# A change to a kernel

A Trainium2 kernel in raw Bass. Each change is traced through the code before it is run; then its result is given, and at the end why.

## The inputs

The reference program's inputs, by name, type and shape:

~~~text
x: float32 [16, 128, 256]
ctx_2048: float32 [16, 128, 256]
mask_BxSxS2_ff0: float32 [16, 128, 128]
g_xattn: float32 [4]
g_ffn: float32 [4]
L0_xattn_Wq: float32 [512, 256]
L0_xattn_Wk: float32 [256, 64]
L0_xattn_Wv: float32 [256, 64]
L0_xattn_Wsk: float32 [256, 64]
L0_xattn_Wsv: float32 [256, 64]
L0_xattn_Wo: float32 [256, 256]
L0_ffn_router_w: float32 [8, 256]
L0_ffn_w1: float32 [8, 256, 128]
L0_ffn_w2: float32 [8, 256, 128]
L0_ffn_w3: float32 [8, 128, 256]
L1_xattn_gamma: float32 []
L1_ffn_gate_w: float32 [8, 256]
L1_ffn_expert_w: float32 [8, 256, 256]
L1_ffn_expert_b: float32 [8, 256]
L2_xattn_wq: float32 [256, 256]
L2_xattn_bq: float32 [256]
L2_xattn_wk: float32 [256, 256]
L2_xattn_bk: float32 [256]
L2_xattn_wv: float32 [256, 256]
L2_xattn_bv: float32 [256]
L2_xattn_wo: float32 [256, 256]
L2_xattn_bo: float32 [256]
L2_ffn_factors: float32 [8, 256, 256]
L2_ffn_bias: float32 [256]
L3_ffn_w12: float32 [8, 256, 256]
L3_ffn_w3: float32 [8, 256, 128]
L3_ffn_router_w: float32 [8, 256]
L3_ffn_expert_bias: float32 [8]
L3_ffn_sw1: float32 [1024, 256]
L3_ffn_sw2: float32 [1024, 256]
L3_ffn_sw3: float32 [256, 1024]
~~~

## The kernel

This version passes the check below. Parts that the changes do not touch are left out, as marked.

~~~python
import numpy as np
from contextlib import ExitStack
import concourse.bass as bass
from concourse import mybir
F32 = mybir.dt.float32
BF16 = mybir.dt.bfloat16
F32R = mybir.dt.float32r
U32 = mybir.dt.uint32
I32 = mybir.dt.int32
ALU = mybir.AluOpType
ACT = mybir.ActivationFunctionType
AX = mybir.AxisListType
NB = 16
T = 128
C = 256
NC = C // 128
# ... lines 17 to 20 left out
NQB = T // QB
# ... lines 22 to 34 left out
TOP_E = 8
# ... lines 36 to 40 left out
    def __init__(self, sem, per, credit=0, base=0):
        self.sem, self.per, self.credit = sem, per, base + credit
        self.given = credit
    def at(self, item, k):
        return item * self.per + (k + self.credit)
def bass_program(nc, a, out, n_stages=8):
    ctx = ExitStack()
    with ctx:
        def sb(name, shape, dt=F32):
            return ctx.enter_context(nc.sbuf_tensor(name, shape, dt))
# ... lines 51 to 55 left out
        def bank(n, k=1):
            return psum[:, 512 * n:512 * (n + k)]
# ... lines 58 to 72 left out
        xn = sb("xn", [128, 2, 2, C])
        xnT = sb("xnT", [128, 2, NC, 2 * T])
        zero_ready = sem("zero_ready")
        waited = sem("waited")
# ... lines 77 to 93 left out
        ctxT = sb("ctxT", [128, 2, NC, T])
# ... lines 95 to 107 left out
        o_n = sb("o_n", [128, NQB, 64])
        oT0 = sb("oT0", [128, NC, T])
# ... lines 110 to 127 left out
        half = sb("half", [128, 2, 9])
# ... lines 129 to 172 left out
        qpad = sb("qpad", [128, 16, 32])
# ... lines 174 to 186 left out
        def over(at, name, shape, dt=F32):
# ... lines 188 to 206 left out
        w7_raw = [w7_raw01[:, 0], w7_raw01[:, 1], w7_raw2[:], PT[:, 4096:4096 + W7C]]
        with nc.sbuf_tensor("q_parts", [128, 2, H0, R0], BF16) as q_parts:
# ... lines 209 to 220 stand in the diff
        cwp = over(pad_at, "cwp", [128, 2, 2, 9, TOP_E], BF16)
        cwr = over(pad_at + 576, "cwr", [128, 2, TOP_E])
# ... lines 223 to 313 left out
        LN = [("stats", 1, 0), ("mv", 1, 0), ("veps", 1, 0), ("rstd", 1, 0), ("xn", 1, 0)]
        stage_flags(0, [
            ("ctx_loaded0", 16, 0), ("ctx_loaded1", 16, 0),
            ("stats", 1, 0), ("mv", 1, 0), ("veps", 1, 0), ("rstd", 1, 0), ("xn", 1, 0), ("xnT_psum", 1, 0), ("xnT", 1, 0),
            ("qkv_psum", 1, 0), ("qkv", 2, 0), ("qparts", 4, 0), ("kparts", 4, 0), ("placed", len(VALUE_ROWS), 0),
            ("kT_psum", 1, 0), ("qT_psum", 2, 0), ("qkT", 3, 0),
            ("sq", 5, 0), ("mx", 5, 0), ("mparts", 4, 0), ("mxT_psum", 1, 0), ("mxT", 1, 0),
# ... lines 321 to 341 left out
        count_psum, table_ready, zeroed = sem("count_psum"), sem("table_ready"), sem("zeroed")
# ... lines 343 to 354 left out
        tile_flags7 = ["xT_psum", "xT", "qT_psum", "q_psum", "k_psum", "pvc", "pvT", "mxT_psum", "oT", "oT_psum", "on"]
        stage_flags(2, LN + [("parts", 4, 0), ("q_stored0", 16, 0), ("q_stored1", 16, 0), ("v_loaded0", 16, 0), ("v_loaded1", 16, 0), ("v", 1, 0),
                             ("sq", 4, 0), ("mx", 4, 0), ("mparts", 4, 0), ("mxT_psum", 1, 0), ("mxT", 2, 0), ("st", 8, 0), ("p", 8, 0),
# ... lines 358 to 361 left out
        EARLY_CTX = ("ctx_loaded0", "ctx_loaded1", "rows_loaded0", "rows_loaded1")
        stage_flags("early", [(n, 16, 0) for n in EARLY_CTX] + [("k_psum", 1, 0), ("qkv", 1, 0)])
        stage_flags(4, LN + [("msk_loaded0", 16, 0), ("msk_loaded1", 16, 0), ("msk", 2, 0), ("quant", 3, 0), ("xq", 2, 0), ("xT_psum", 1, 0), ("xT", 1, 0), ("q_psum", 1, 0),
                             ("qdve", 2, 0), ("qT_psum", 1, 0), ("qT", 1, 0), ("sq", 2, 0), ("mx", 2, 0), ("p", 4, 0), ("st", 2, 0), ("mxT", 2, 0), ("v", 1, 0),
                             ("pv", 1, 0), ("pvc", 1, 0), ("pvT", 1, 0), ("rden", 1, 0), ("on", 1, 0),
                             ("oquant", 5, 0), ("oT_psum", 1, 0), ("oT", 1, 0), ("y", 1, 0), ("fin", 2, 0)])
        kv_psum, kv_copied = f["early", "k_psum"], f["early", "qkv"]
        kv_stored = [sem("kv_stored0"), sem("kv_stored1")]
        ctx_in = [f["early", n] for n in EARLY_CTX]
# ... lines 371 to 374 left out
        class TileLoop:
            def __init__(self, st, base, names, weights, buffers):
# ... lines 377 to 379 left out
                self.wh, self.wl = weights
# ... lines 381 to 397 left out
        def s0_sp_first(sp):
            for b in range(2):
                sp.dma_start(ctxT[:, b], a["ctxT"][:, b]).then_inc(f[0, f"ctx_loaded{b}"].sem, 16)
        def s0_sp(sp):
# ... lines 402 to 435 stand in the diff
            sl = 2 + t % 2
            dve.wait_ge(x_done.sem, t + 1)
# ... lines 438 to 482 left out
        def front_places(pe, q):
# ... lines 484 to 487 left out
            if q > 0:
                nc.tensor.matmul(o.rearrange("p (u e) -> p u e", u=2), onesb[:], earlier[:].unsqueeze(1).to_broadcast([128, 2, TOP_E]), start=True, stop=False, skip_group_check=True)
            nc.tensor.matmul(o, tri[:], two, start=(q == 0), stop=False, skip_group_check=True)
            nc.tensor.matmul(o[:, 8:16], onesb[:], hot2[:, 2 * q], start=False, stop=True, skip_group_check=True).then_inc(place_psum.sem, 1)
        def front_route(dve, q, k, gate):
# ... lines 493 to 511 left out
            elif k == 4:
                o = V.tensor_tensor(hot, bc(iota8[:].unsqueeze(1).unsqueeze(1), both), bc(idf[:].unsqueeze(3), both), ALU.is_equal)
# ... lines 514 to 522 left out
            elif k == 7:
                dve.wait_ge(place_psum.sem, place_psum.at(q, 1))
                o = V.tensor_tensor(place[:], bank(0)[:, 272:288].rearrange("p (u e) -> p u e", u=2), bc(region0.unsqueeze(1), [128, 2, TOP_E]), ALU.add)
            elif k == 8:
                o = V.tensor_tensor(ohs[:], hot, bc(place[:].unsqueeze(2), both), ALU.mult)
# ... lines 528 to 531 left out
            elif k == 11:
                dve.wait_ge(th_ready.sem, th_ready.at(q, 1))
                o = V.tensor_scalar(wk_all[:, 2 * q:2 * q + 2, 0:1], th[:, :, 0:1], half[:, 1, gate:gate + 1], half[:, 0, gate:gate + 1], ALU.mult, ALU.add)
            elif k == 12:
                o = V.tensor_scalar(wk_all[:, 2 * q:2 * q + 2, 1:2], th[:, :, 0:1], half[:, 0, gate:gate + 1], half[:, 0, gate:gate + 1], ALU.mult, ALU.add)
# ... lines 537 to 543 stand in the diff
                                        in_=xn1[:, t % 4], in_offset=None).then_inc(scattered[t % 4], 16)
        def front_count(dve):
            q = NB // 2
# ... lines 547 to 553 left out
        def front_table(dve, k, counts, base):
# ... lines 555 to 570 left out
            elif k == 5:
                o = V.tensor_tensor(tcmp[:, 0], bc(iota_t.unsqueeze(2), one), bc(upto[0:1].unsqueeze(1), one), ALU.is_ge)
            elif k == 6:
                o = V.tensor_tensor(tcmp[:, 1], tcmp[:, 0], bc(n_tiles[0:1, 2].unsqueeze(1), one), ALU.mult)
# ... lines 575 to 599 left out
        def unit_high(act, e):
            if e == 0:
                act.wait_ge(w_loaded[1], 16 * W13_PIECES)
# ... lines 603 to 647 left out
        def ln_apply(s, dve, b, i4, out_):
            F = lambda n: f[s, n]
            dve.wait_ge(F("rstd").sem, F("rstd").at(b, 1))
            nc.vector.tensor_scalar(out_, x[:, b], mv[:, i4, 0:1], rstd[:, i4], ALU.subtract, ALU.mult).then_inc(F("xn").sem, 1)
# ... lines 652 to 678 left out
        def pipeline(eng, first, body, last, ahead=1, n_items=NB):
# ... lines 680 to 684 left out
                    body(i * 2 + u, i * 2 + (u + 1), i * 2 + (u + 1 + ahead), (u + 1) % 2, i + (1 + u + ahead) // 2, i + (1 + u) // 2)
            for b in range(2 * loops + 1, n_items):
                n = b + ahead if b + ahead < n_items else None
# ... lines 688 to 694 stand in the diff
        def among(b):
            return not isinstance(b, int) or 0 <= b < NB
        def s0_dve(dve):
            F = lambda n: f[0, n]
            V = nc.vector
            def wait(n, b, k):
                dve.wait_ge(F(n).sem, F(n).at(b, k))
# ... lines 702 to 706 left out
            def q_high(n, s):
                wait("qkv", n, 2)
                V.tensor_copy(qp(s, 0, 3), q_view(s).unsqueeze(2).to_broadcast([128, H0, 3, D0])).then_inc(F("qparts").sem, 1)
            def q_rest(n, s):
                wait("qparts", n, 1)
                V.tensor_tensor(rv, q_view(s), qp(s, 0, 1).rearrange("p h o d -> p h (o d)"), ALU.subtract).then_inc(F("qparts").sem, 1)
            def q_low(n, s):
                wait("qparts", n, 2)
                V.tensor_copy(qp(s, 1, 2), rv.unsqueeze(2).to_broadcast([128, H0, 2, D0])).then_inc(F("qparts").sem, 1)
                wait("qparts", n, 3)
                V.tensor_tensor(qp(s, 5, 1).rearrange("p h o d -> p h (o d)"), rv, qp(s, 1, 1).rearrange("p h o d -> p h (o d)"), ALU.subtract).then_inc(F("qparts").sem, 1)
            def normalise(p):
# ... lines 719 to 722 left out
                V.tensor_tensor(o_n[:].rearrange("p q h -> p (q h)").rearrange("p (m u d) -> p m u d", u=2, d=D0),
                                pv[:, :, 0:16].rearrange("p m (u d) -> p m u d", u=2),
                                rden[:, 0:32].rearrange("p (m u) -> p m u", u=2).unsqueeze(3).to_broadcast([128, 16, 2, D0]), ALU.mult).then_inc(F("on").sem, 1)
# ... lines 726 to 728 left out
            def maxima(b, k):
                fill = SCORE_FILLS[k]
                w, m, u0 = QUERY_WINDOWS[fill[0][0]][1], len(fill), 4 * fill[0][0] + fill[0][1]
                wait("sq", b, k + 1)
                src = bank(4, 2).rearrange("p (e c) -> p e c", e=2)[:, :, 0:m * w].rearrange("p e (j w) -> p e j w", w=w)
                V.tensor_reduce(mx0[:, u0:u0 + m].rearrange("p j e -> p e j"), src, axis=AX.X, op=ALU.max, negate=True).then_inc(F("mx").sem, 1)
            def split_maxima(b):
                wait("mx", b, 5)
                split3(V, dve, mx0[:].rearrange("p (q j) e -> p q e j", j=4), lambda r: mxp0[:, :, :, 4 * r:4 * r + 4],
                       mxr0[:].rearrange("p (q e j) -> p q e j", e=2, j=4), F("mparts"), b)
            def body(i, s, half_i):
# ... lines 740 to 744 left out
                if among(b):
                    maxima(b, 0)
# ... lines 747 to 750 left out
                if among(b):
                    maxima(b, 1)
# ... lines 753 to 761 left out
                if among(b):
                    maxima(b, 2)
# ... lines 764 to 769 left out
                if among(m):
                    ln_apply(0, dve, m, s, xn[:, s, 0])
                if even:
                    steps(t // 2 - 1, (11,))
                if among(b):
                    maxima(b, 3)
# ... lines 776 to 790 left out
                if among(b):
                    maxima(b, 4)
# ... lines 793 to 806 left out
        def s0_act(act):
            F = lambda n: f[0, n]
            A = nc.scalar
            def wait(n, b, k):
                act.wait_ge(F(n).sem, F(n).at(b, k))
# ... lines 812 to 817 left out
            def body(i, s, half_i):
# ... lines 819 to 832 left out
                if among(pp):
                    wait("oT_psum", pp, 1)
                    A.copy(oT0[:], bank(2)[:, C:2 * C].rearrange("p (c t) -> p c t", c=NC)).then_inc(F("oT").sem, 1)
# ... lines 836 to 862 left out
                if among(m):
                    wait("qkv_psum", m, 1)
                    A.activation(q_f[:, s], bank(0)[:, 128:384], ACT.Copy, scale=float(D0) ** -0.5).then_inc(F("qkv").sem, 1)
                    if among(b):
                        wait("placed", b, len(VALUE_ROWS))
                    A.copy(kv_f[:, s], bank(0).rearrange("p (c k) -> p c k", c=4)[:, 0:4:3, :]).then_inc(F("qkv").sem, 1)
            s0_turns(act, body)
        def s0_pe(pe):
            F = lambda n: f[0, n]
            MM = nc.tensor.matmul
            def wait(n, b, k):
                pe.wait_ge(F(n).sem, F(n).at(b, k))
            def known(b, k=0):
                return not isinstance(b, int) or b > 0 or k > 0
            def transpose_xn(m, s):
                wait("xn", m, 1)
# ... lines 879 to 883 left out
            def project(m, s, turn):
# ... lines 885 to 890 left out
                t.then_inc(F("qkv_psum").sem, 1)
# ... lines 892 to 905 left out
            def scores(b, s, k):
                if known(b, k):
                    wait("mx", b, k)
                plain(pe)
                fill = SCORE_FILLS[k]
                w, m = QUERY_WINDOWS[fill[0][0]][1], len(fill)
                mk = MASK_AT[fill[0][0]]
                for e in range(2):
                    h = slice(64 * e, 64 * e + 64)
                    MM(bank(4 + e)[:, 0:m * w].rearrange("p (u w) -> p u w", w=w), ohq0[h], mskq[h, mk:mk + w].unsqueeze(1).to_broadcast([64, m, w]), start=True, stop=False, skip_group_check=True)
                for u, (qb, j) in enumerate(fill):
                    k0 = QUERY_WINDOWS[qb][0]
                    for e in range(2):
                        h = slice(64 * e, 64 * e + 64)
                        t = MM(bank(4 + e)[:, u * w:(u + 1) * w], qTs[s][h, j, qb].rearrange("p g q -> p (g q)"), kTs[s][h, j, k0:k0 + w], start=False, stop=True, skip_group_check=True)
                t.then_inc(F("sq").sem, 1)
# ... lines 922 to 950 left out
            def body(i, s, half_i):
# ... lines 952 to 973 left out
                if among(b):
                    scores(b, s, 1)
# ... lines 976 to 979 left out
                if among(pp):
                    wait("on", pp, 1)
                    for c in range(NC):
                        t = nc.tensor.transpose(bank(2)[:, C + 128 * c:C + 128 * (c + 1)], o_n[:].rearrange("p q h -> p (q h)")[:, 128 * c:128 * (c + 1)], ident[:])
                    t.then_inc(F("oT_psum").sem, 1)
                if among(b):
                    scores(b, s, 2)
# ... lines 987 to 994 left out
                if among(b):
                    scores(b, s, 3)
                if among(p):
                    key_scores(p, 1 - s, 3)
                if among(pp):
                    wait("oT", pp, 1)
                    for c in range(NC):
                        t = MM(bank(2)[:, 0:C], oT0[:, c], w0o[:, c], start=(c == 0), stop=(c == NC - 1))
# ... lines 1003 to 1007 left out
                if among(b):
                    scores(b, s, 4)
# ... lines 1010 to 1029 left out
                for k in EARLY_PE.get(i, ()):
                    context_pe(pe, k)
            s0_turns(pe, body)
        def s0_pool(pool):
# ... lines 1034 to 1036 left out
            def wait(n, b, k):
                pool.wait_ge(F(n).sem, F(n).at(b, k))
                plain(pool)
# ... lines 1040 to 1055 left out
            def place_values(b, s):
# ... lines 1057 to 1059 left out
                for k, (r0, c, blk, tiles) in enumerate(VALUE_ROWS):
# ... lines 1061 to 1066 left out
                    else:
                        P.tensor_copy(dst, src.unsqueeze(1).to_broadcast([32, 2, HK0, D0])).then_inc(F("placed").sem, 1)
# ... lines 1069 to 1085 left out
                    front_scatter(pool, NB - 1)
            s0_turns(pool, body)
        def stage_over(eng, s):
            if s > 0:
                eng.wait_ge(*ends[s - 1])
        MAGIC = 1.5 * 2 ** 23
        def context_pe(pe, k):
            o, ct = bank(4 + k % 4), ctx_early[k % 4]
            if k == 0:
                pe.wait_ge(w_loaded[3], 32)
            pe.wait_ge(ctx_in[k % 4].sem, ctx_in[k % 4].at(k // 4, 16))
            if k >= 4:
                pe.wait_ge(kv_copied.sem, kv_copied.at(k - 4, 1))
            for c in range(NC):
                nc.tensor.matmul(o[:, C:2 * C], ct[:, c], wvT[:, c], start=(c == 0), stop=(c == NC - 1), skip_group_check=True)
            for g in range(2):
                for c in range(NC):
                    t = nc.tensor.matmul(o[:, 128 * g:128 * (g + 1)], wkT[:, c, g], ct[:, c], start=(c == 0), stop=(c == NC - 1), skip_group_check=True)
            t.then_inc(kv_psum.sem, 1)
        def context_act(act, k):
            o, to = bank(4 + k % 4), stage_kv[:, k % 2]
            act.wait_ge(kv_psum.sem, kv_psum.at(k, 1))
            if k >= 2:
                act.wait_ge(kv_stored[k % 2], 16 * (k // 2))
            for g in range(2):
                nc.scalar.activation(to[:, 128 * g:128 * (g + 1)], o[:, 128 * g:128 * (g + 1)], ACT.Identity, bias=bkc[:, g:g + 1])
            nc.scalar.copy(to[:, C:2 * C], o[:, C:2 * C]).then_inc(kv_copied.sem, 1)
            if k + 4 < NB:
                act.dma_start(ctx_early[k % 4], a["ctxT"][:, k + 4]).then_inc(ctx_in[k % 4].sem, 16)
            act.wait_ge(kv_copied.sem, kv_copied.at(k, 1))
            act.dma_start(kvd[k], to).then_inc(kv_stored[k % 2], 16)
        def quant_scale(dve, src, sc, fl, item):
            V = nc.vector
            V.tensor_reduce(sc[:, 0:1], src, axis=AX.X, op=ALU.max, apply_absolute_value=True).then_inc(fl.sem, 1)
            dve.wait_ge(fl.sem, fl.at(item, 1))
# ... lines 1121 to 1191 left out
        def ff_apply(st, dve, p, s):
            for u in range(2):
                ln_apply(st, dve, 2 * p + u, 2 * s + u, xn[:, s, u])
        def ff_front_pe(st, pe, p, s):
            F = lambda n: f[st, n]
            pe.wait_ge(F("xn").sem, F("xn").at(2 * p + 1, 1))
            for c in range(NC):
                for u in range(2):
                    t = nc.tensor.transpose(bank(0)[:, 256 * c + 128 * u:256 * c + 128 * (u + 1)], xn[:, s, u, 128 * c:128 * (c + 1)], ident[:])
# ... lines 1201 to 1216 left out
        def bc(ap, shape):
            return ap.to_broadcast(shape)
# ... lines 1219 to 1320 left out
        def pair_transpose(pe, n):
            F = lambda k: f[7, k]
            pe.wait_ge(F("xn").sem, F("xn").at(2 * n + 1, 1))
# ... lines 1324 to 1340 left out
        def way_rstd(pool, n):
# ... lines 1342 to 1346 left out
            P.tensor_tensor(rstdR[:, r], vepsR[:], minus_half[:].unsqueeze(1).to_broadcast([128, 2, 1]), ALU.pow).then_inc(r7_rstd.sem, 1)
# ... lines 1348 to 1663 left out
        def tiles_sp(sp, L):
            def load(j):
                if j < N_TILES:
                    sl = j % 8
                    if j >= 8:
                        sp.wait_ge(L.t_psum.sem, L.t_psum.at(j - 8, 1))
                    row = sp.value_load(table[0:1, 0, j:j + 1], min_val=0, max_val=TOP_E * REGION + (TOP_E - 1) * T)
                    sp.dma_start(L.xt[:, sl], xs[bass.ds(row, T)]).then_inc(xt_in[sl], 16)
# ... lines 1672 to 1883 left out
        def s3_pool(pool):
# ... lines 1885 to 1887 left out
            def weight_parts(n, s):
# ... lines 1889 to 1892 left out
                P.tensor_copy(cwp[:, s, :, 0:3], bc(two.unsqueeze(2), [128, 2, 3, TOP_E])).then_inc(M.sem, 1)
# ... lines 1894 to 1898 left out
                P.tensor_copy(cwp[:, s, :, 3:6], bc(cwr[:].unsqueeze(2), [128, 2, 3, TOP_E])).then_inc(M.sem, 1)
                pool.wait_ge(M.sem, M.at(n, 3))
                plain(pool)
                P.tensor_tensor(cwp[:, s, :, 6:9], bc(cwr[:].unsqueeze(2), [128, 2, 3, TOP_E]), cwp[:, s, :, 3:6], ALU.subtract).then_inc(M.sem, 1)
# ... lines 1903 to 1915 left out
        def quantise_x(dve, b, s):
            q = f[4, "quant"]
            dve.wait_ge(f[4, "xn"].sem, f[4, "xn"].at(b, 1))
# ... lines 1919 to 2022 left out
            def wait(n, b, k):
                sp.wait_ge(F(n).sem, F(n).at(b, k))
# ... lines 2025 to 2054 left out
        def normalise(V, eng, n, s):
# ... lines 2056 to 2059 left out
            V.tensor_scalar(xn[:, s, 0], x[:, n], mv[:, s, 0:1], rstd[:, s], ALU.subtract, ALU.mult).then_inc(f[2, "xn"].sem, 1)
        def operands(V, eng, n, s):
            fl, stored = f[2, "xn"], f[2, f"q_stored{s}"]
# ... lines 2063 to 2065 left out
            split3(V, eng, xn[:, s, 0], lambda r: xparts[:, s, r], xres[:], f[2, "parts"], n)
# ... lines 2067 to 2070 left out
            def wait(n, b, k):
                pool.wait_ge(F(n).sem, F(n).at(b, k))
                plain(pool)
# ... lines 2074 to 2107 left out
        def s2_dve(dve):
            F = lambda n: f[2, n]
            V = nc.vector
            def wait(n, b, k):
                dve.wait_ge(F(n).sem, F(n).at(b, k))
# ... lines 2113 to 2121 left out
                V.scalar_tensor_tensor(q_tmp[:], bank(2 + s)[:, 0:C], gg[:], bc_sb[:, 0:C], ALU.mult, ALU.mult).then_inc(F("on").sem, 1)
            def maxima(b, k):
                wait("sq", b, k + 1)
                V.tensor_reduce(mx2[:, k // 2, 4 * (k % 2):4 * (k % 2) + 4], bank(4 - 4 * (k % 2), 2).rearrange("p (h l) -> p h l", h=4),
                                axis=AX.X, op=ALU.max, negate=True).then_inc(F("mx").sem, 1)
            def body(i, s):
                pp, b, n = i - 2, i, i + 3
                if inside(b):
                    maxima(b, 0)
                    maxima(b, 1)
                if inside(n):
                    if n >= 2:
                        wait("xn", n - 2, 1)
# ... lines 2135 to 2142 left out
                if inside(b):
                    maxima(b, 2)
                if inside(pp):
                    scale(pp, s)
                if inside(b):
                    maxima(b, 3)
                    wait("mx", b, 4)
                    split3(V, dve, mx2[:], lambda n: mxp2[:, :, n], mxr2[:], F("mparts"), b)
            if n_stages > 4:
                s4_weights_dve(dve)
            s2_turns(body)
        def s2_act(act):
            F = lambda n: f[2, n]
            def body(i, s):
                p, b = i - 1, i
                if inside(p):
                    for k in range(4):
                        for half in range(2):
                            act.wait_ge(F("st").sem, F("st").at(p, 2 * k + half + 1))
                            nc.scalar.activation(PT[:, 1024 * k + 512 * half:1024 * k + 512 * (half + 1)], bank(6 + half), ACT.Exp, scale=0.25).then_inc(F("p").sem, 1)
                        if k == 1 and inside(i + 5):
                            weigh(act, i + 5)
# ... lines 2165 to 2171 stand in the diff
                    src = bank(2 + s).bitcast(BF16)[0:24, 0:256].unsqueeze(1).to_broadcast([24, 4, C])
# ... lines 2173 to 2178 stand in the diff
            def wait(n, b, k):
                pe.wait_ge(F(n).sem, F(n).at(b, k))
            def scores(b, k):
                if k < 2:
                    if b > 0:
                        wait("mx", b - 1, k + 3)
                else:
                    wait("mx", b, k - 1)
                if k == 0:
                    pe.wait_ge(q_in2[b % 3], b // 3 * 96 + 96)
                    pe.wait_ge(k_in2[b % 3], b // 3 * 96 + 96)
                qt, h0 = k // 2, 4 * (k % 2)
                for h in range(4):
                    t = MM(bank(4 - 4 * (k % 2), 2)[:, 256 * h:256 * (h + 1)], qop[0:96, b % 3, h0 + h, 128 * qt:128 * (qt + 1)], kop[b % 3][0:96, h0 + h], start=True, stop=True)
                t.then_inc(F("sq").sem, 1)
# ... lines 2194 to 2218 left out
            pe.wait_ge(sel2_in, 48)
            for k in LATER[2]:
                context_pe(pe, k)
# ... lines 2222 to 2228 stand in the diff
                    scores(b, 2)
                if inside(p):
                    key_scores(p, 1)
                    values(p, 1 - s, 0)
                if inside(b):
                    scores(b, 3)
# ... lines 2235 to 2239 left out
                if inside(n):
                    scores(n, 0)
# ... lines 2242 to 2247 left out
                if inside(p):
                    values(p, 1 - s, 3).then_inc(F("pv").sem, 1)
# ... lines 2250 to 2255 stand in the diff
        def s4_sp(sp):
            F = lambda n: f[4, n]
            def load_mask(b):
                sp.dma_start(msk[:, b % 2], a["mask"][:, b]).then_inc(F(f"msk_loaded{b % 2}").sem, 16)
            def load_kv(b):
                sp.dma_start(kv4[:, b % 4], kvd[b]).then_inc(ctx_in[b % 4].sem, 16)
# ... lines 2262 to 2274 left out
        def kv_loaded(eng, b):
            eng.wait_ge(ctx_in[b % 4].sem, ctx_in[b % 4].at(NB // 4 + b // 4, 16))
        y_tmp = xres
        def s4_pool(pool):
# ... lines 2279 to 2281 left out
            def wait(n, b, k):
                pool.wait_ge(F(n).sem, F(n).at(b, k))
                plain(pool)
# ... lines 2285 to 2300 left out
            def apply(m, s):
# ... lines 2302 to 2304 left out
                P.tensor_scalar(xn[:, s, 0], x[:, m], mv[:, s, 0:1], rstd[:, s], ALU.subtract, ALU.mult).then_inc(F("xn").sem, 1)
            def round_x(m, s):
                wait("quant", m, 3)
                wait("xT_psum", m - 1, 1)
                quant_round(P, pool, xn[:, s, 0], qx[:], qsc[:, s], qt_p, F("xq"), m, 0)
# ... lines 2310 to 2323 left out
            def body(b, s):
# ... lines 2325 to 2341 left out
                if b == NB - 2 and n_stages > 5:
# ... lines 2343 to 2356 left out
        def s4_dve(dve):
            F = lambda n: f[4, n]
            V = nc.vector
            def wait(n, b, k):
                dve.wait_ge(F(n).sem, F(n).at(b, k))
            def copy_x(b):
                wait("xT_psum", b, 1)
                V.tensor_copy(qxT[:], bank(0).bitcast(BF16)[:, 0:256].rearrange("p (c t) -> p c t", c=2)).then_inc(F("xT").sem, 1)
            def scale(b, s):
                wait("q_psum", b, 1)
# ... lines 2367 to 2369 left out
                for e in range(2):
                    t = V.tensor_tensor(qpad[:].rearrange("p (g e r) w -> p g e r w", e=2, r=4)[:, :, e, :, 16 * e:16 * e + 16],
# ... lines 2372 to 2374 left out
            def maxima(b, k):
                wait("sq", b, k + 1)
                V.tensor_reduce(mx4[:, 2 * k:2 * k + 2].rearrange("p r g -> p (r g)"), bank(4 + 2 * k, 2).rearrange("p (h l) -> p h l", h=8),
                                axis=AX.X, op=ALU.max, negate=True).then_inc(F("mx").sem, 1)
# ... lines 2379 to 2381 left out
            ov = o_n[:].rearrange("p q h -> p (q h)")
            def finish(p):
                wait("pvT", p, 1)
                pv = bank(3).rearrange("p (h w) -> p h w", w=32)
                V.reciprocal(rden[:, 0:16].unsqueeze(2), pv[:, :, 16:17]).then_inc(F("rden").sem, 1)
                wait("rden", p, 1)
                V.tensor_tensor(ov.rearrange("p (g r d) -> p r g d", r=4, d=16), pv.rearrange("p (r g) w -> p r g w", r=4)[:, :, :, 0:16],
                                rden[:, 0:16].rearrange("p (r g) -> p r g", r=4).unsqueeze(3).to_broadcast([128, 4, 4, 16]), ALU.mult).then_inc(F("on").sem, 1)
            def quantise_o(p):
                wait("on", p, 1)
                quant_scale(dve, ov, osc[:], F("oquant"), p)
                wait("oquant", p, 3)
                quant_round(V, dve, ov, qo[:], osc[:], qt_f[:], F("oquant"), p, 3)
            def output_scale(p):
                wait("y", p, 1)
                if p > 0:
                    dve.wait_ge(x_done.sem, p + 2 * NB)
# ... lines 2399 to 2410 stand in the diff
                    scale(n, 1 - s)
                if m < NB:
                    wait("xn", m, 1)
# ... lines 2414 to 2430 stand in the diff
                    ff_stats(5, dve, 1, 1)
            copy_x(0)
# ... lines 2433 to 2439 left out
        def s4_act(act):
            F = lambda n: f[4, n]
            A = nc.scalar
            def wait(n, b, k):
                act.wait_ge(F(n).sem, F(n).at(b, k))
# ... lines 2445 to 2451 left out
            def exponentials(b, k):
                wait("mx", b, k + 1)
# ... lines 2454 to 2459 left out
            def copy_p(b, k):
                wait("st", b, k + 1)
                if k == 0 and b > 0:
                    wait("pv", b - 1, 1)
                A.copy(pT4[:, 2 * k:2 * k + 2].rearrange("p r g q -> p (r g q)"), bank(4 + 2 * k, 2)).then_inc(F("mxT").sem, 1)
            def body(b, s):
# ... lines 2466 to 2468 left out
                if 0 <= p < NB:
                    copy_p(p, 1)
                if b == NB and n_stages > 5:
# ... lines 2472 to 2481 stand in the diff
        def s4_pe(pe):
            F = lambda n: f[4, n]
            MM = nc.tensor.matmul
            p4 = PT[:, 0:2048].rearrange("p (r g l) -> p r g l", r=4, g=4)
            def wait(n, b, k):
                pe.wait_ge(F(n).sem, F(n).at(b, k))
# ... lines 2488 to 2494 left out
            def project(b):
# ... lines 2496 to 2498 left out
                t.then_inc(F("q_psum").sem, 1)
            def transpose_q(b):
                wait("qdve", b, 2)
                qv = qpad[:].rearrange("p h d -> p (h d)")
# ... lines 2503 to 2505 left out
            def scores(b, s, k):
                if b > 0:
                    wait("mxT", b - 1, k + 1)
                if k == 0:
                    wait("msk", b, 2)
                    kv_loaded(pe, b)
                for r in (2 * k, 2 * k + 1):
                    for part in range(2):
                        MM(bank(4 + r).rearrange("p (g l) -> p g l", g=4), ident_r[:], mskp[:, s, part].unsqueeze(1).to_broadcast([128, 4, T]), start=(part == 0), stop=False, skip_group_check=True)
                if k == 0:
                    wait("qT", b, 1)
                for g in range(4):
                    for r in (2 * k, 2 * k + 1):
                        t = MM(bank(4 + r)[:, 128 * g:128 * (g + 1)], qT4[32 * r:32 * r + 32, s, g], kv4[32 * r:32 * r + 32, b % 4, 128 * (g // 2):128 * (g // 2 + 1)], start=False, stop=True, skip_group_check=True)
                t.then_inc(F("sq").sem, 1)
            def transpose_p(b, k):
                for r in (2 * k, 2 * k + 1):
                    wait("p", b, r + 1)
                    for g in range(4):
                        t = nc.tensor.transpose(bank(4 + r)[:, 128 * g:128 * (g + 1)], p4[:, r, g], ident[:])
                t.then_inc(F("st").sem, 1)
# ... lines 2527 to 2548 left out
            def output(p):
                wait("oT", p, 1)
                if p > 0:
                    wait("fin", p - 1, 1)
                for c in range(2):
                    t = MM(bank(1)[:, C:2 * C], qoT[:, c], qwT[:, 1, c], start=(c == 0), stop=(c == 1), skip_group_check=True)
# ... lines 2555 to 2584 stand in the diff
            transpose_q(0)
            s4_turns(body)
        RAW_SLOTS = ("w7_raw0", "w7_raw1", "msk_loaded0", "msk_loaded1")
# ... lines 2588 to 2592 left out
        def s6_sp(sp):
            F = lambda n: f[6, n]
            def load(b):
                sp.dma_start(ctxT[:, b % 2], a["ctxT"][:, b]).then_inc(F(f"ctx_loaded{b % 2}").sem, 16)
# ... lines 2597 to 2600 left out
            for b in range(2):
                load(b)
# ... lines 2603 to 2609 left out
            for b in range(NB - 2):
# ... lines 2611 to 2616 left out
                load(b + 2)
        sgm = PT[:, 5120:6144].rearrange("p (s n m) -> p s n m", s=2, n=2)
        def s6_dve(dve):
            F = lambda n: f[6, n]
            def apply(b):
                ln_apply(6, dve, b, b % 2, xn[:, b % 2, 0])
# ... lines 2623 to 2627 left out
            for b in range(NB):
# ... lines 2629 to 2633 left out
                if n_stages > 7 and b == NB - 2:
# ... lines 2635 to 2640 left out
                if n_stages > 7 and b == NB - 3:
# ... lines 2642 to 2650 left out
        def s6_pe(pe):
            F = lambda n: f[6, n]
            MM = nc.tensor.matmul
            def scores(b):
                pe.wait_ge(F("xn").sem, F("xn").at(b, 1))
                pe.wait_ge(rows_in(b).sem, rows_in(b).at(b // 4, 16))
                for n in range(2):
                    t = MM(bank(2 + b % 2)[:, C * n:C * (n + 1)], xn[:, b % 2, 0, 128 * n:128 * (n + 1)], ctx_rows[b % 4], start=True, stop=True)
                t.then_inc(F("s_psum").sem, 1)
            scores(0)
            for b in range(NB):
                if b + 1 < NB:
                    scores(b + 1)
                elif n_stages > 7:
# ... lines 2665 to 2668 left out
                for n in range(2):
                    t = MM(bank(4 + b % 2)[:, 0:C], ctxT[:, b % 2, n], sgm[:, b % 2, n], start=(n == 0), stop=(n == 1))
                t.then_inc(F("y").sem, 1)
            if n_stages > 7:
# ... lines 2673 to 2691 left out
        def _(sp):
# ... lines 2693 to 2708 left out
            if n_stages > 1:
                tiles_sp(sp, L1)
            if n_stages > 2:
# ... lines 2712 to 2717 stand in the diff
                s4_sp(sp)
                stage_over(sp, 5)
            if n_stages > 6:
                s6_sp(sp)
            if n_stages > 7:
                tiles_sp(sp, L7)
            done = sem("stored")
            for q in range(4):
                if n_stages == 8:
                    sp.wait_ge(f[7, "acc"].sem, f[7, "acc"].at(2 * q + 2, 0))
                    sp.wait_ge(combined7.sem, combined7.at(4 * q + 3, 1))
                else:
                    sp.wait_ge(*ends[n_stages - 1])
# ... lines 2731 to 2733 left out
        def _(act):
# ... lines 2735 to 2746 left out
            for s, prog in enumerate((None, lambda: tiles_act(act, L1), lambda: s2_act(act), lambda: s3_act(act), lambda: s4_act(act),
                                      lambda: s5_act(act), lambda: s6_act(act), lambda: s7_act(act))):
                if 0 < s < n_stages:
# ... lines 2750 to 2757 left out
        def _(dve):
# ... lines 2759 to 2761 left out
            V.memset(qpad[:], 0.0)
# ... lines 2763 to 2778 left out
            V.tensor_scalar(half[:, 0], gates[:], 0.5, None, ALU.mult)
            V.tensor_scalar(half[:, 1], gates[:], -0.5, None, ALU.mult)
# ... lines 2781 to 2784 left out
            if n_stages > 1:
# ... lines 2786 to 2788 left out
            if n_stages > 2:
                stage_over(dve, 2)
                s2_dve(dve)
            if n_stages > 3:
                stage_over(dve, 3)
                s3_dve(dve)
            if n_stages > 4:
# ... lines 2796 to 2798 left out
            if n_stages > 5:
                stage_over(dve, 5)
                s5_dve(dve)
            if n_stages > 6:
                stage_over(dve, 6)
                s6_dve(dve)
            if n_stages > 7:
# ... lines 2806 to 2808 left out
        def _(pool):
# ... lines 2810 to 2827 left out
            for s in range(1, n_stages):
# ... lines 2829 to 2851 left out
        def _(pe):
# ... lines 2853 to 2856 left out
            for s, prog in enumerate((None, lambda: tiles_pe(pe, L1), lambda: (s4_weights_pe(pe) if n_stages > 4 else None, s2_pe(pe)), lambda: s3_pe(pe), lambda: s4_pe(pe),
                                      lambda: s5_pe(pe), lambda: s6_pe(pe), lambda: s7_pe(pe))):
                if 0 < s < n_stages:
# ... lines 2860 to 2863 left out
                    if s in (1, 3):
                        pe.wait_ge(w_loaded[1], 16 * W13_PIECES)
# ... lines 2866 to 2872 left out
                        pe.wait_ge(f[6, "w7_low"].sem, NB)
                    prog()
# ... lines 2875 to 2881 stand in the diff
        return ((u + 0x7FFF + ((u >> 16) & 1)) >> 16).astype(np.uint16)
    def back(bits):
# ... lines 2884 to 2888 left out
    d["ctxT"] = np.ascontiguousarray(inp["ctx_2048"].reshape(NB, T, NC, 128).transpose(3, 0, 2, 1))
# ... lines 2890 to 2973 left out
~~~

## The check

Each version is built for the chip and then run in the instruction-level simulator with its race detector on. The run must end, and the outputs must be finite and agree with the reference within bounds. A version can fail by a data race, a semaphore race, a deadlock, NaN or inf, wrong values, a read of memory that it has not written, or a refusal by the build. The simulator fills memory that was never written with NaN and refuses most reads of bytes that still belong to an earlier tile.

## Change 1, to the kernel above

~~~diff
--- before.py
+++ after.py
@@ -209,12 +209,12 @@
             kop01 = q_parts[:].rearrange("p s h r -> p (s h r)")[0:120].rearrange("p (s h n) -> p s h n", s=2, h=8)
         kop = [kop01[:, 0], kop01[:, 1], PT[0:120, 4096:5120].bitcast(BF16).rearrange("p (h n) -> p h n", h=8)]
         mskp = sb("mskp", [128, 2, 2, T], F32R)
-        sb("mskp_rest", [128, 512])
+        ctx_slots = sb("ctx_slots", [128, 2, NC, T])
         wkv = PT[:, 5120:6144]
         wkT = wkv[:, 0:512].rearrange("p (c g m) -> p c g m", c=NC, g=2)
         wvT = wkv[:, 512:1024].rearrange("p (c n) -> p c n", c=NC)
         stage_kv = xnT[:].rearrange("p s c t -> p s (c t)")
-        ctx_early = [ctxT[:, 0], ctxT[:, 1], xn[:, 0, 1].rearrange("p (c t) -> p c t", c=NC), xn[:, 1, 1].rearrange("p (c t) -> p c t", c=NC)]
+        ctx_early = [ctxT[:, 0], ctxT[:, 1], ctx_slots[:, 0], ctx_slots[:, 1]]
         ident_r = sb("ident_r", [128, 128], F32R)
         pad_at = here()
         sb("pad", [128, 896])
@@ -402,34 +402,41 @@
             F = lambda n: f[0, n]
             def load(b, s):
                 sp.dma_start(ctxT[:, s], a["ctxT"][:, b]).then_inc(F(f"ctx_loaded{s}").sem, 16)
-            def clear(q):
-                if q > 0:
-                    sp.wait_ge(zeroed, 16 * q)
+            def clear(q, half):
+                if q > 0 or half > 0:
+                    sp.wait_ge(zeroed, 32 * q + 16 * half)
                 else:
                     sp.wait_ge(zero_ready, 2)
+                e = TOP_E // 2
                 if q < NB:
                     rows = xs[0:TOP_E * REGION].rearrange("(e q p) d -> q p e d", e=TOP_E, p=T)[q]
                 else:
                     rows = xs[TOP_E * REGION:].rearrange("(e p) d -> p e d", p=T)
-                sp.dma_start(rows, qpad[:, 0:8].rearrange("p h w -> p (h w)").unsqueeze(1).to_broadcast([T, TOP_E, C])).then_inc(zeroed, 16)
+                sp.dma_start(rows[:, e * half:e * (half + 1)], qpad[:, 0:8].rearrange("p h w -> p (h w)").unsqueeze(1).to_broadcast([T, e, C])).then_inc(zeroed, 16)
             def weights(k):
                 m = 10240 // W13_PIECES
                 sp.dma_start(arena[:, m * k:m * (k + 1)], a["w13"][:, m * k:m * (k + 1)]).then_inc(w_loaded[1], 16)
-            for n in range(NB - 2):
+            def behind(b, k):
+                sp.wait_ge(F("mx").sem, F("mx").at(b, k))
+            for n in range(NB):
                 sp.wait_ge(F("qkv_psum").sem, F("qkv_psum").at(n, 1))
-                load(n + 2, n % 2)
+                if n < NB - 2:
+                    load(n + 2, n % 2)
+                else:
+                    sp.dma_start(ctx_early[n % 2], a["ctxT"][:, n % 2]).then_inc(ctx_in[n % 2].sem, 16)
+                    sp.dma_start(ctx_early[2 + n % 2], a["ctxT"][:, 2 + n % 2]).then_inc(ctx_in[2 + n % 2].sem, 16)
                 if n >= 1:
-                    clear(n - 1)
-                if n % 3 == 2:
-                    weights(n // 3)
-            for s in range(2):
-                sp.dma_start(ctx_early[2 + s], a["ctxT"][:, 2 + s]).then_inc(ctx_in[2 + s].sem, 16)
-            for s in range(2):
-                sp.wait_ge(F("qkv_psum").sem, F("qkv_psum").at(NB - 2 + s, 1))
-                sp.dma_start(ctx_early[s], a["ctxT"][:, s]).then_inc(ctx_in[s].sem, 16)
-                clear(NB - 3 + s)
-            for q in range(NB - 1, NB + 1):
-                clear(q)
+                    clear(n - 1, 0)
+                    behind(n - 1, 2)
+                    weights(n - 1)
+                    behind(n - 1, 4)
+                    clear(n - 1, 1)
+            clear(NB - 1, 0)
+            behind(NB - 1, 2)
+            weights(NB - 1)
+            clear(NB - 1, 1)
+            clear(NB, 0)
+            clear(NB, 1)
             sp.dma_start(wkT, a["wkT"]).then_inc(w_loaded[3], 16)
             sp.dma_start(wvT, a["wvT"]).then_inc(w_loaded[3], 16)
         def front_stats(dve, t):
@@ -537,7 +544,7 @@
             o.then_inc(route.sem, 1)
         def front_scatter(pool, t):
             pool.wait_ge(route.sem, route.at(t // 2, 11))
-            pool.wait_ge(zeroed, 16 * (t + 1 if t < NB - 1 else NB + 1))
+            pool.wait_ge(zeroed, 32 * (t + 1 if t < NB - 1 else NB + 1))
             plain(pool)
             for k in range(2):
                 pool.indirect_dma_start(out=xs[:], out_offset=bass.IndirectOffsetOnAxis(ap=rows_u[:, t, k:k + 1], axis=0),
@@ -688,7 +695,7 @@
                 body(b - 1, b, n, b % 2, n and n // 2, b // 2)
             last(n_items - 1, (n_items - 1) % 2)
         EARLY_PE = {NB + 1: (0, 1), NB + 2: (2,), NB + 3: (3,)}
-        LATER = {1: (4, 5, 6, 7, 8), 2: (9, 10, 11, 12, 13, 14, 15)}
+        LATER = {1: (4, 5, 6, 7, 8), 2: (9, 10, 11, 12), 3: (13, 14, 15)}
         def s0_turns(eng, body):
             for i in range(-2, NB + 4):
                 body(i, i % 2, i // 2)
@@ -2165,7 +2172,7 @@
                 elif inside(i + 5):
                     weigh(act, i + 5)
                 if i < 0:
-                    for k in LATER[2][2 * (i + 3):2 * (i + 3) + 2 + (i == -1)]:
+                    for k in LATER[2][2 * (i + 3):2 * (i + 3) + 2]:
                         context_act(act, k)
                 if inside(b):
                     act.wait_ge(F("mxT_psum").sem, F("mxT_psum").at(b, 1))
@@ -2173,6 +2180,8 @@
                     for e in range(2):
                         nc.scalar.copy(qop[96:120, b % 3].rearrange("p (m e) n -> p m e n", e=2)[:, :, e], src).then_inc(F("mxT").sem, 1)
             s2_turns(body)
+            for k in LATER[3]:
+                context_act(act, k)
         def s2_pe(pe):
             F = lambda n: f[2, n]
             MM = nc.tensor.matmul
@@ -2222,7 +2231,7 @@
             def body(i, s):
                 p, b, n = i - 1, i, i + 1
                 if n == 0:
-                    pe.wait_ge(kv_copied.sem, kv_copied.at(NB, 0))
+                    pe.wait_ge(kv_copied.sem, kv_copied.at(LATER[3][0], 0))
                 if inside(p):
                     key_scores(p, 0)
                 if inside(b):
@@ -2250,6 +2259,9 @@
                 if inside(n):
                     scores(n, 1)
             s2_turns(body)
+            for k in LATER[3]:
+                context_pe(pe, k)
+            pe.wait_ge(kv_copied.sem, kv_copied.at(NB, 0))
         def s4_turns(body):
             for i in range(NB + 2):
                 body(i, i % 2)
@@ -2399,12 +2411,12 @@
                 V.scalar_tensor_tensor(y_tmp[:], bank(1)[:, C:2 * C], osc[:, 1:2], rows4[:, 4], ALU.mult, ALU.mult).then_inc(F("fin").sem, 1)
             def body(b, s):
                 pp, p, n, m = b - 2, b - 1, b + 1, b + 2
+                if b < NB:
+                    maxima(b, 0)
+                if n < NB:
+                    copy_x(n)
                 if m < NB:
                     ln_stats(4, dve, m, None, s)
-                if n < NB:
-                    copy_x(n)
-                if b < NB:
-                    maxima(b, 0)
                 if 0 <= pp:
                     output_scale(pp)
                 if n < NB:
@@ -2414,17 +2426,18 @@
                     quant_scale(dve, xn[:, s, 0], qsc[:, s], F("quant"), m)
                 if 0 <= p < NB:
                     copy_values(p)
-                    finish(p)
                 if b < NB:
                     maxima(b, 1)
                 if b == NB - 1 and n_stages > 5:
                     for k in range(2):
                         ff_apply(5, dve, k, k)
+                if 0 <= p < NB:
+                    finish(p)
+                    quantise_o(p)
+                if b == NB - 1 and n_stages > 5:
                     dve.wait_ge(x_done.sem, 2 * NB + 8)
                     for k in range(2):
                         ff_stats(5, dve, 2 + k, k)
-                if 0 <= p < NB:
-                    quantise_o(p)
                 if b == NB - 2 and n_stages > 5:
                     dve.wait_ge(x_done.sem, 2 * NB + 4)
                     ff_stats(5, dve, 0, 0)
@@ -2472,10 +2485,10 @@
                     ff_front_act(5, act, 0, 0)
                 if b < NB:
                     exponentials(b, 0)
+                    copy_p(b, 0)
                 if n < NB:
                     copy_q(n, 1 - s)
                 if b < NB:
-                    copy_p(b, 0)
                     exponentials(b, 1)
             copy_q(0, 0)
             s4_turns(body)
@@ -2555,30 +2568,29 @@
                 t.then_inc(F("y").sem, 1)
             def body(b, s):
                 pp, p, n = b - 2, b - 1, b + 1
+                if b < NB:
+                    scores(b, s, 0)
                 if n < NB:
                     transpose_x(n)
-                if b < NB:
-                    scores(b, s, 0)
                 if b == NB and n_stages > 5:
                     ff_front_pe(5, pe, 0, 0)
                 if 0 <= pp:
                     transpose_o(pp)
                 if 0 <= p < NB:
                     transpose_p(p, 1)
+                if 0 <= pp:
+                    output(pp)
                 if n < NB:
                     project(n)
-                if 0 <= pp:
-                    output(pp)
                 if 0 <= p < NB:
                     values(p, 1 - s)
                 if b < NB:
                     scores(b, s, 1)
+                    transpose_p(b, 0)
                 if n < NB:
                     transpose_q(n)
                 if 0 <= p < NB:
                     transpose_values(p)
-                if b < NB:
-                    transpose_p(b, 0)
             transpose_x(0)
             project(0)
             stage_over(pe, 4)
@@ -2712,6 +2724,7 @@
                 s2_sp(sp)
             if n_stages > 3:
                 stage_over(sp, 3)
+                sp.wait_ge(kv_psum.sem, kv_psum.at(NB, 0))
                 sp.dma_start(factors, a["w5"]).then_inc(w_loaded[5], 16)
             if n_stages > 4:
                 sp.wait_ge(f[3, "y"].sem, f[3, "y"].at(NB // 2 - 2, 4))
@@ -2875,7 +2888,7 @@
 LOADS_0 = 16 * (2 + 2 + 4)
 LOADS_1 = 16 * 4
 LOADS_R = 16 * 4
-W13_PIECES = 4
+W13_PIECES = 16
 def layouts(inp):
     def bf16(v):
         u = np.ascontiguousarray(v, np.float32).view(np.uint32).astype(np.uint64)
~~~

### Trace

1. Hunks in diff order.
   - `mskp_rest` becomes `ctx_slots` [128,2,NC,T]. `ctx_early[2]` and `[3]` move from `xn[:, s, 1]` to it.
   - `s0_sp`: `clear` split into halves on `zeroed`; 16 weight pieces; `behind` waits on `mx`; context loads moved to n = 14, 15.
   - `front_scatter`: threshold 32 per step.
   - `LATER`: items 13, 14, 15 moved to a new group 3.
   - `s2_act`, `s2_pe`: group 3 runs after `s2_turns`; the PE gate is `kv_copied.at(13, 0)`, with a final wait for 16.
   - Stage 4 DVE, ACT and PE bodies reordered.
   - SP waits `kv_psum.at(NB, 0)` before loading `factors`.
   - `W13_PIECES` 4 to 16.

2. Size of the new buffer. `ctx_slots` is 2·2·128 fp32 = 512 words = 2048 B per partition, the same as `mskp_rest`. Total space and all later addresses are unchanged, so there is no space refusal. An element `ctx_slots[:, 0]` is [128, 2, 128], as `ct[:, c]` and the DMA from `a["ctxT"][:, k]` need. Shapes close.

3. Whose bytes are these? The lines just above are `with nc.sbuf_tensor("q_parts", [128, 2, H0, R0], BF16) as q_parts:` with a body that only forms `kop01`. The block then ends, which frees the space, and `mskp`, this buffer, `ident_r` and `pad` are allocated next.
   - `kop01` splits each partition into s=2, h=8, n. `kop[2]` is 1024 fp32 words viewed as BF16, thus 8 × 256, and stage 2 writes 256 score columns from `kop[b % 3][0:96, h0 + h]`. So n = 256 and H0·R0 = 2048.
   - `q_parts` is 2·2048·2 = 8192 B.
   - The following allocations: `mskp` 2048, `ctx_slots` 2048, `ident_r` 512, `pad` 896·4 = 3584. Their sum is 8192 B exactly.
   - The four tensors therefore refill the freed range. `mskp_rest` was filler over bytes that `q_parts` and `kop01` still use through their views.
   - `q_parts[:, 0]` is bytes 0 to 4095. `ctx_slots` is bytes 2048 to 4095: the upper half of the heads of `q_parts[:, 0]`, and heads 4 to 7 of `kop[0]`.

4. Does stage 0 use those bytes when the new loads run? `q_high(n, s)` writes `qp(s, 0, 3)` for all H0 heads after `wait("qkv", n, 2)`. The definition of `qp` is left out. Its head count, D0 slots per head, the `s` index and the `qparts` flag match the shape of `q_parts` [128, 2, H0, R0], so `qp` is taken as a view of it.
   - n = 14: SP passes `qkv_psum.at(14, 1)`, then issues `sp.dma_start(ctx_early[n % 2], ...)` into `ctxT[:, 0]` and `sp.dma_start(ctx_early[2 + n % 2], ...)` into `ctx_slots[:, 0]`.
   - On the same increment ACT makes `q_f` and `kv_f` of item 14, raising `qkv`. DVE then runs `q_high(14, 0)`, `q_rest`, `q_low`, all writing slot 0 of the parts.
   - SP waits on nothing from `qparts`, and DVE waits on nothing from `ctx_in[2]`. DMA write and DVE writes overlap at bytes 2048 to 3071 with no order.
   - n = 15: the DMA into `ctx_slots[:, 1]`, bytes 3072 to 4095, still falls in slot 0 of the parts, whose item 14 contents are read on the way to `qT_psum`. The only wait is `qkv_psum.at(15, 1)`; whether PE has finished those reads by then rests on left-out lines.

5. Does the conflict depend on the reading of `qp`? Stage 2 tests it separately through `kop`, whose printed view is certain.
   - `context_act(10)` and `(11)` issue the loads of items 14 and 15 into `ctx_early[2]` and `[3]`, at the start of stage 2, i < 0.
   - `context_pe(14)` and `(15)` read them only after `s2_turns`.
   - Between, `scores(b, k)` reads `kop[0]` for b = 0, 3, …, 15, after `k_in2[0]` reaches 96, 192, …. Its heads 4 to 7 (k odd) are exactly `ctx_slots`.
   - PE's gate is now `kv_copied.at(13, 0)`: ACT's copies through item 12. It says nothing of the DMA for item 15, whose completion is on `ctx_in[3]`, waited only in `context_pe(15)`.
   - Hence the context load of item 15 and the reads of `kop[0]` for b = 0 are also unordered. Even if ordered, the later key loads replace items 14 and 15. The Trainium skill page on DMA engines says the completion semaphore is the ordering available between DMAs; none of these loads waits on another's.

6. Were the old slots different? `xn[:, s, 1]` is separate memory from `q_parts`, while stages 0 and 2 print writes only to `xn[:, s, 0]`. The overlap is created by this diff.

7. `clear`. Call order is (0,0), (0,1), (1,0), … with waits at `32q + 16·half`: 0 (through `zero_ready`), 16, 32, …. Each clear waits for its predecessor's full 16, so one DMA at a time counts on `zeroed`. 17·2·16 = 544, which equals the last scatter's 32·17. `rows[:, 4·half:4·half+4]` matches the [T, 4, C] source. Closes.

8. Weights. `weights(n - 1)` for n = 1…15 gives pieces 0 to 14, then `weights(NB - 1)` piece 15; m = 640, 16·640 = 10240. The printed waits use `16 * W13_PIECES` = 256. Closes.

9. `behind`. `mx` counts 5 per item and `SCORE_FILLS` index reaches 4, so thresholds 2 and 4 are reached. SP waiting there delays clears, weights and the next `load`. At n the wait concerns item n-1, whose context was loaded two trips earlier, so SP does not hold back its own condition; no cycle is visible.

10. Context counts. PE runs 13, 14, 15 and ACT `LATER[3]` runs the same three. `context_pe(13)` needs `kv_copied` 10. The slice `LATER[2][2*(i+3):...+2]` gives 9, 10 at i = -3 and 11, 12 at i = -1 only if indices fit: i = -3 gives 0:2, i = -2 gives 2:4, i = -1 gives an empty slice. All four are covered provided the turns start at -3, left out. Counts close.

11. Stage 4. PE: `scores(b,0)`, …, `scores(b,1)`, `transpose_p(b,0)`, `transpose_q(n)`. ACT: `copy_p(b,1)` of the previous item, `exponentials(b,0)`, `copy_p(b,0)`, `copy_q(n)`. `transpose_p(b,0)` needs `p` from `exponentials(b,0)`, before ACT waits on `st`, so no cycle. DVE: `finish(p)` follows `maxima(b,1)`; PE's `transpose_values(p)` needs `scale(n)` through `transpose_q(n)`, which DVE issues earlier. No cycle is visible.

12. Ranking. The first fault met is at the end of stage 0, n = 14: the DMA into `ctx_slots[:, 0]` against DVE's part writes on the same bytes. The stage 2 collision with `kop[0]` stands behind it and does not rest on `qp`. Wrong values would also follow, but the race detector has the unordered pair first. The forecast is a data race.

Verdict before the run: it fails with a data race (chance of passing: 5 in 100).

### Result

The version failed with a data race.

~~~text
RaceCondition: Single-core race (core 0)
WRITE(q_parts) without proper synchronization with prior op WRITE(ctx_slots) that updates rows_loaded0 to 16, but this WRITE only waited on rows_loaded0 >= 0. The prior op is SDMA packets on HWDGE queue of SP (qSPDynamicHW) engines 0,1,2,3,4,5,6,7,8,9,10,11,12,13,14,15 (#71 on engine 0).
Prior Instruction I-229 :  SP DMACopy out=[dt.float32@ctx_slots_set:[[512, 128], [1, 256]]] in=[dt.float32@in_ctxT_set+512:[[4096, 128], [1, 256]]] queue=qSPDynamicHW mode=Copy oob_is_err=True cce_op=AluOpType.bypass single_packet=False ant_dge_precooked=True  update:S[rows_loaded0]+=16
Current Instruction I-5511 : DVE TensorCopy wait:S[qkv]>=30 out=[dt.bfloat16@q_parts_set:[[4096, 128], [64, 32], [16, 3], [1, 8]]] in=[dt.float32@q_f_set:[[512, 128], [8, 32], [0, 3], [1, 8]]]  update:S[qparts]++1
~~~

## Trying a fix

Step 4 found it: `rows_loaded0` is `ctx_in[2]`, I-229 the SP load of item 2 into `ctx_slots[:, 0]`, and I-5511, with `qkv` at 30 = 2·14+2, is `q_high(14, 0)`. The slots return to `xn[:, s, 1]`; stage 3's writes there then need `kv_psum` 16.

~~~diff
--- before.py
+++ after.py
@@ -210,10 +210,10 @@
         kop = [kop01[:, 0], kop01[:, 1], PT[0:120, 4096:5120].bitcast(BF16).rearrange("p (h n) -> p h n", h=8)]
         mskp = sb("mskp", [128, 2, 2, T], F32R)
-        ctx_slots = sb("ctx_slots", [128, 2, NC, T])
+        sb("mskp_rest", [128, 512])
         wkv = PT[:, 5120:6144]
         wkT = wkv[:, 0:512].rearrange("p (c g m) -> p c g m", c=NC, g=2)
         wvT = wkv[:, 512:1024].rearrange("p (c n) -> p c n", c=NC)
         stage_kv = xnT[:].rearrange("p s c t -> p s (c t)")
-        ctx_early = [ctxT[:, 0], ctxT[:, 1], ctx_slots[:, 0], ctx_slots[:, 1]]
+        ctx_early = [ctxT[:, 0], ctxT[:, 1], xn[:, 0, 1].rearrange("p (c t) -> p c t", c=NC), xn[:, 1, 1].rearrange("p (c t) -> p c t", c=NC)]
         ident_r = sb("ident_r", [128, 128], F32R)
         pad_at = here()
@@ -2805,4 +2805,5 @@
             if n_stages > 3:
                 stage_over(dve, 3)
+                dve.wait_ge(kv_psum.sem, kv_psum.at(NB, 0))
                 s3_dve(dve)
             if n_stages > 4:
~~~

The loads no longer touch `q_parts` or `kop[0]`, and the space total stays the same. The DVE wait of 16 orders `context_pe(14)` and `context_pe(15)` before `ff_apply` refills `xn[:, s, 1]`; neither needs stage 3, so no cycle shows. The risk lies in left-out lines: stage 2 may use `xn[:, s, 1]` or `xnT`, now held until its end, and a left-out wait on `kv_stored` may come too early. The reordered stage 4 is also untested. Chance of passing: 60 in 100.

The patched version failed with a data race.

~~~text
PsumBankConflict: PSUM bank conflict (core 0): DVE READ(psum) and the earlier PE WRITE(psum) both use PSUM bank 1, partitions 0-31, and nothing orders them: the earlier instruction is PE instruction #5992 and engine DVE is only synchronized with PE instructions through #5990. Two engines may not access one 2048-byte PSUM bank within the same 32-partition quadrant at the same time, reads included and whether or not their bytes overlap (here partitions 0-127 on PE and 0-127 on DVE): the bank is one single-ported RAM per partition and the hardware does not arbitrate. On trn2 the NEFF runs to completion and NRT reports TRAINIUM_NC_ERROR_TYPE_PSUM_COLLISION (NRT_EXEC_COMPLETED_WITH_ERR, code 1004), a colliding read can return corrupted data and a colliding Activation or DVE write is mostly dropped; measured for every pairing of a PE write, an Activation read or write and a DVE read or write in one block, clean across quadrants and across banks. Order the two with a semaphore wait, or put them on different banks. (neuron-cc's scheduler fences such pairs, in a pass concourse does not run; T
~~~

### A second try, on top of the first

The first fault is gone; another that it hid now shows. The message, cut at its end, names no source line: DVE reads `psum` bank 1, PE #5992 wrote it, and DVE has seen PE only through #5990. Stage 4's `output(pp)` writes `bank(1)[:, C:2 * C]`, then raises `y`; `output_scale(pp)` waits for `y` and reads that bank. The change put `project(n)` after `output(pp)`. Its projection likely fills the rest of bank 1, so `y` (likely #5990) no longer covers it. With `project(n)` first, `y` covers both writes. `copy_x(n)`, for which `project(n)` likely waits, follows the preceding trip's `output_scale` and `scale` on DVE. `output(pp)` follows the earlier `transpose_q(b)`, whose `qdve` wait covers `scale(b)`. A wait for `fin` before `project(n)` would also do, but adds a dependency; the swap restores an order that passed.

~~~diff
--- before.py
+++ after.py
@@ -2579,8 +2579,8 @@
                 if 0 <= p < NB:
                     transpose_p(p, 1)
+                if n < NB:
+                    project(n)
                 if 0 <= pp:
                     output(pp)
-                if n < NB:
-                    project(n)
                 if 0 <= p < NB:
                     values(p, 1 - s)
~~~

The DVE read in `output_scale(pp)` now follows both PE writers of bank 1, because `y` comes after `project(n)`. No count or space changes. No cycle shows: `copy_x(n)` needs only `transpose_x(n)`, which PE issues first, and DVE reaches it before it waits for `y`. The remaining risk is another bank shared in left-out lines by the other reordered steps, or a fault in stage 5 or later, which may not have been reached yet. Chance of passing: 77 in 100.

The patched version passed the check.

The run confirms that the patched version passes the check; it was not run on a chip. The patches cure both faults. They give up the slots outside `xn`, `output(pp)` ahead of `project(n)`, and the overlap of DVE's stage 3 start with items 13 to 15; the `kv_psum` wait stands ahead of all of `s3_dve`, though the writes that it is meant for are taken to be those of `ff_apply`, whose call in stage 3 is left out. No run tests that wait alone. The bank of `project(n)` was a guess at left-out lines.

## Why change 1 failed

A DMA and an engine that touch the same bytes, at least one of them writing, need an order between them, such as a semaphore gives: the later one waits until the earlier one has completed, for a DMA by its full count; this comes from the message and the Trainium skill on DMA. The kernel before the change was protected by naming the filler nowhere else. A chip is exposed to the same fault, as the bytes really coincide.

The second fault falls under a different rule, in its message and on the Trainium skill's PSUM page: two engines may not access one bank in the same quadrant at once, even at disjoint columns and reads included, so each such pair of accesses has to be ordered. Before the change, `project(n)` stood ahead of `output(pp)`, so that `y` covered both PE writes before the DVE read.

The trace in hindsight. The forecast was right. Steps 3 and 4 decided it: the 8192 B sum and n = 14. Step 4 took `qp` to be a view of `q_parts` without its definition; the message confirms it.

False: step 4, "The only wait is `qkv_psum.at(15, 1)`": SP has also passed `behind(13, 4)`; whether that covers PE's reads of item 14 rests on left-out lines. Also step 4, "all writing slot 0 of the parts": `q_rest` only reads the parts and writes `rv`; `q_high` and `q_low` write them. Step 9, "loaded two trips earlier": item n-1 is loaded at trip n-3, three earlier. Step 10, "11, 12 at i = -1": i = -2, as the same sentence says after its colon.

Step 5's second fault, `kop[0]` over contexts 14 and 15, was never reported by a run; the patched version has no such overlap. Step 11 sought only cycles and never asked whether `output(pp)` before `project(n)` leaves `bank(1)` shared. The first try's run reported a conflict on bank 1, and the patched version, with the two calls swapped back, passed.

To carry over. When a raw Bass change gives a name to an allocation that was unnamed filler, add up the addresses from the last closed allocation block and check which older views still write or read those bytes while the new data is live. When it reorders an engine's steps, check also that any two accesses by different engines to one PSUM bank in the same quadrant, reads included, are still ordered.
